# A change to a kernel

A Trainium2 kernel in Tile for eight cores. Each change is traced through the code before it is run; then its result is given, and at the end why.

## The inputs

From the reference program:

~~~python
kernel_name = 'mk_vit_tower_cls_d1_tok_img1024_r4_31c033'
~~~

The reference program's inputs, by name, type and shape, before any split over the cores:

~~~text
x: bfloat16 [64, 3, 96, 96]
cls_tok: bfloat16 [1, 1, 256]
L0_tok_W: bfloat16 [256, 768]
L0_tok_b: bfloat16 [256]
L0_tok_pos_embd: bfloat16 [1, 36, 256]
L0_attn_Wq: bfloat16 [256, 256]
L0_attn_Wk: bfloat16 [256, 256]
L0_attn_Wv: bfloat16 [256, 256]
L0_attn_Wo: bfloat16 [256, 256]
L0_ffn_gate_w: bfloat16 [16, 256]
L0_ffn_gate_bias: bfloat16 [16]
L0_ffn_w1: bfloat16 [16, 128, 256]
L0_ffn_w2: bfloat16 [16, 256, 128]
L0_ffn_w3: bfloat16 [16, 128, 256]
L0_ffn_ws1: bfloat16 [128, 256]
L0_ffn_ws2: bfloat16 [256, 128]
L0_ffn_ws3: bfloat16 [128, 256]
~~~

## The kernel

This version passes the check below.

~~~python
from contextlib import ExitStack
from concourse import mybir
BF = mybir.dt.bfloat16
F32 = mybir.dt.float32
ALU = mybir.AluOpType
ACTF = mybir.ActivationFunctionType
AX = mybir.AxisListType
TILES = [(0, 3), (3, 3), (6, 2)]
BIG = 1.0e30
def input_shard_spec():
    e = ("core_a", "core_b", "hbm")
    return {
        "x": (e, None, None, None),
        "L0_ffn_w1": (e, None, None),
        "L0_ffn_w2": (e, None, None),
        "L0_ffn_w3": (e, None, None),
    }
def kernel(tc, ins, outs):
    nc = tc.nc
    ins = {k: v[tuple(slice(None) for _ in v.shape)] for k, v in ins.items()}
    out = outs[0][:, :, :]
    x = ins["x"]
    PE, V, S, G = nc.tensor, nc.vector, nc.scalar, nc.gpsimd
    with ExitStack() as ctx:
        const = ctx.enter_context(tc.tile_pool(name="const", bufs=1))
        work = ctx.enter_context(tc.tile_pool(name="work", bufs=2))
        small = ctx.enter_context(tc.tile_pool(name="small", bufs=3))
        hpool = ctx.enter_context(tc.tile_pool(name="hp", bufs=17))
        psh = ctx.enter_context(tc.psum_pool(name="psh", bufs=1))
        psg = ctx.enter_context(tc.psum_pool(name="psg", bufs=3))
        pss = ctx.enter_context(tc.psum_pool(name="pss", bufs=2))
        def ps(shape, dt=F32):
            return psg.tile(shape, dt, name="g", tag="g")
        def ps2(shape, dt=F32):
            return pss.tile(shape, dt, name="s", tag="s")
        xs = const.tile([96, 3, 768], BF, name="xs")
        xv = x.rearrange("b c h w -> (b c h w)").rearrange("(j p f) -> p j f", j=3, p=96)
        for j in range(3):
            nc.sync.dma_start(out=xs[:, j, :], in_=xv[:, j, :])
        W_sb = const.tile([128, 2, 768], BF, name="W_sb")
        Wv_ = ins["L0_tok_W"].rearrange("(a p) d -> p a d", p=128)
        for a in range(2):
            nc.sync.dma_start(out=W_sb[:, a], in_=Wv_[:, a])
        posb = const.tile([128, 256], BF, name="posb")
        V.memset(posb[:], 0.0)
        nc.sync.dma_start(out=posb[0:1, :], in_=ins["cls_tok"][0])
        nc.sync.dma_start(out=posb[1:37, :], in_=ins["L0_tok_pos_embd"][0])
        nc.sync.dma_start(out=posb[37:38, :], in_=ins["L0_tok_b"].unsqueeze(0))
        Wq = const.tile([128, 2, 256], BF, name="Wq")
        Wk = const.tile([128, 2, 256], BF, name="Wk")
        Wv = const.tile([128, 2, 288], BF, name="Wv")
        Wo = const.tile([128, 2, 256], BF, name="Wo")
        V.memset(Wv[:, :, 256:288], 0.0)
        nc.sync.dma_start(out=Wk[:], in_=ins["L0_attn_Wk"].rearrange("(a p) d -> p a d", p=128))
        nc.sync.dma_start(out=Wq[:], in_=ins["L0_attn_Wq"].rearrange("(a p) d -> p a d", p=128))
        w13 = const.tile([128, 2, 2, 256], BF, name="w13")
        w2n = const.tile([128, 2, 2, 128], BF, name="w2n")
        nc.sync.dma_start(out=w13[:, 0], in_=ins["L0_ffn_w1"].rearrange("e i d -> i e d"))
        nc.sync.dma_start(out=w13[:, 1], in_=ins["L0_ffn_w3"].rearrange("e i d -> i e d"))
        nc.sync.dma_start(out=w2n[:], in_=ins["L0_ffn_w2"].rearrange("e (a p) i -> p e a i", p=128))
        nc.sync.dma_start(out=Wv[:, :, 0:256], in_=ins["L0_attn_Wv"].rearrange("(a p) d -> p a d", p=128))
        nc.sync.dma_start(out=Wo[:], in_=ins["L0_attn_Wo"].rearrange("(a p) d -> p a d", p=128))
        ws13 = const.tile([128, 2, 256], BF, name="ws13")
        ws2 = const.tile([128, 2, 128], BF, name="ws2")
        nc.sync.dma_start(out=ws13[:, 0], in_=ins["L0_ffn_ws1"])
        nc.sync.dma_start(out=ws13[:, 1], in_=ins["L0_ffn_ws3"])
        nc.sync.dma_start(out=ws2[:], in_=ins["L0_ffn_ws2"].rearrange("(a p) i -> p a i", p=128))
        gw = const.tile([16, 256], BF, name="gw")
        nc.sync.dma_start(out=gw[:], in_=ins["L0_ffn_gate_w"])
        gbias = const.tile([128, 16], BF, name="gbias")
        nc.sync.dma_start(out=gbias[:], in_=ins["L0_ffn_gate_bias"].partition_broadcast(128))
        ident = const.tile([128, 128], BF, name="ident")
        G.memset(ident[:], 0.0)
        G.affine_select(out=ident[:], in_=ident[:], compare_op=ALU.not_equal, fill=1.0,
                        base=0, pattern=[[-1, 128]], channel_multiplier=1)
        sel = const.tile([128, 8, 37], BF, name="sel")
        G.memset(sel[:], 0.0)
        G.affine_select(out=sel[:], in_=sel[:], compare_op=ALU.not_equal, fill=1.0,
                        base=-37, pattern=[[0, 8], [0, 37]], channel_multiplier=1)
        G.memset(sel[:, :, 0:1], 0.0)
        G.affine_select(out=sel[:], in_=sel[:], compare_op=ALU.not_equal, fill=1.0,
                        base=0, pattern=[[0, 8], [-1, 37]], channel_multiplier=1)
        patchT = const.tile([128, 6, 8, 37], BF, name="patchT")
        G.memset(patchT[:, :, :, 0:1], 0.0)
        mhalf = const.tile([128, 1], F32, name="mhalf")
        G.memset(mhalf[:], -0.5)
        hm = const.tile([128, 8], F32, name="hm")
        G.memset(hm[:], 1.0)
        G.affine_select(out=hm[:], in_=hm[:], compare_op=ALU.is_ge, fill=0.0,
                        base=0, pattern=[[-16, 8]], channel_multiplier=1)
        G.affine_select(out=hm[:], in_=hm[:], compare_op=ALU.is_ge, fill=0.0,
                        base=15, pattern=[[16, 8]], channel_multiplier=-1)
        qz = const.tile([128, 2, 8 * 111 + 148], BF, name="qz")
        V.memset(qz[:], 0.0)
        cmask = const.tile([128, 37], BF, name="cmask")
        G.memset(cmask[:], 0.0)
        G.affine_select(out=cmask[:], in_=cmask[:], compare_op=ALU.is_ge, fill=-BIG,
                        base=0, pattern=[[-1, 37]], channel_multiplier=1)
        vm = const.tile([111, 3], F32, name="vm")
        G.memset(vm[:], 1.0)
        G.affine_select(out=vm[:], in_=vm[:], compare_op=ALU.is_ge, fill=0.0,
                        base=0, pattern=[[-37, 3]], channel_multiplier=1)
        G.affine_select(out=vm[:], in_=vm[:], compare_op=ALU.is_ge, fill=0.0,
                        base=36, pattern=[[37, 3]], channel_multiplier=-1)
        rsel = const.tile([111, 3, 3, 112], BF, name="rsel")
        G.memset(rsel[:].rearrange("p r i k -> p (r i k)").bitcast(F32), 0.0)
        for r in range(3):
            for i in range(3):
                G.tensor_copy(out=rsel[:, r, i, r * 37:r * 37 + 37], in_=ident[0:111, 37 * i:37 * i + 37])
        vexp = const.tile([111, 8, 6, 3, 17], BF, name="vexp")
        G.tensor_copy(out=vexp[:, :, :, :, 16].rearrange("p b g r -> p (b g) r"),
                      in_=vm[:].unsqueeze(1).broadcast_to([111, 48, 3]))
        vz = const.tile([111, 3, 3, 304], BF, name="vz")
        V.memset(vz[:], 0.0)
        pexp, ptz = [], []
        for T in range(3):
            t = const.tile([111, 18, 37], BF, name=f"pexp{T}")
            G.memset(t[:, 16:18, :], 0.0)
            pexp.append(t)
        for T in range(3):
            t = const.tile([111, 6, 444], BF, name=f"ptz{T}")
            V.memset(t[:], 0.0)
            ptz.append(t)
        xsv = xs[:].rearrange("p j (ph wp pw) -> p j wp ph pw", ph=8, wp=6)
        xg = const.tile([96, 3, 6, 8, 16], BF, name="xg")
        for j in range(3):
            V.tensor_copy(out=xg[:, j], in_=xsv[:, j])
        pT4 = patchT[:].rearrange("p (c u) b n -> p c u b n", u=2)
        for wp in range(6):
            p = ps([128, 8, 3, 6, 2], BF)
            pf = p[:].rearrange("p b c h u -> p (b c h u)")
            for j in range(3):
                PE.transpose(pf[:, j * 96:(j + 1) * 96],
                             xg[:, j, wp].rearrange("p a b -> p (a b)"), ident[0:96, 0:96])
            for u in range(2):
                dst = pT4[:, :, u, :, 1 + wp:37:6]
                src = p[:, :, :, :, u].rearrange("p b c h -> p c b h")
                if u == 0:
                    V.tensor_copy(out=dst, in_=src)
                else:
                    S.copy(out=dst, in_=src)
        WT = const.tile([128, 6, 2, 128], BF, name="WT")
        for k0 in (0, 3):
            p = ps2([128, 3, 2, 128], BF)
            for k in range(3):
                for a in range(2):
                    PE.transpose(p[:, k, a, :], W_sb[:, a, (k0 + k) * 128:(k0 + k + 1) * 128], ident[:])
            S.copy(out=WT[:, k0:k0 + 3], in_=p[:])
        h_ps = []
        WTf = WT[:].rearrange("p k a e -> p k (a e)")
        pTf = patchT[:].rearrange("p k b n -> p k (b n)")
        sel_f = sel[:].rearrange("p b n -> p (b n)")
        for T, (b0, ni) in enumerate(TILES):
            P, t0 = ni * 37, b0 * 37
            h = psh.tile([128, 256], F32, name=f"h{T}")
            PE.matmul(h[:P, :], lhsT=sel_f[:, t0:t0 + P], rhs=posb[:], start=True, stop=False)
            for k in range(6):
                PE.matmul(h[:P, :], lhsT=pTf[:, k, t0:t0 + P], rhs=WTf[:, k, :], start=False, stop=(k == 5))
            h_ps.append(h)
        def layernorm_T(T, dst):
            b0, ni = TILES[T]
            P, t0 = ni * 37, b0 * 37
            h = h_ps[T]
            st = small.tile([128, 6], F32, name="st")
            V.bn_stats(out=st[:P], in_=h[:P, :])
            mv = small.tile([128, 2], F32, name="mv")
            V.bn_aggr(out=mv[:P], in_=st[:P])
            ve = small.tile([128, 1], F32, name="ve")
            V.tensor_scalar(out=ve[:P], in0=mv[:P, 1:2], scalar1=1e-5, scalar2=None, op0=ALU.add)
            rs = small.tile([128, 1], F32, name="rs")
            G.tensor_tensor(out=rs[:P], in0=ve[:P], in1=mhalf[:P], op=ALU.pow)
            xn = work.tile([128, 256], BF, name="xn")
            V.tensor_scalar(out=xn[:P], in0=h[:P, :], scalar1=mv[:P, 0:1], scalar2=rs[:P],
                            op0=ALU.subtract, op1=ALU.mult)
            p = ps([128, 2, 112], BF)
            for a in range(2):
                PE.transpose(p[:, a, :P], xn[:P, a * 128:(a + 1) * 128], ident[:P, :P])
            S.copy(out=dst[:, :, t0:t0 + P], in_=p[:, :, :P])
        xnT = const.tile([128, 2, 296], BF, name="xnT")
        for T in range(3):
            layernorm_T(T, xnT)
        wmine = const.tile([128, 2, 6, 128], BF, name="wmine")
        for e in range(2):
            p = ps2([128, 6, 128], BF)
            for m in range(2):
                for a in range(2):
                    PE.transpose(p[:, 2 * m + a], w13[:, m, e, a * 128:(a + 1) * 128], ident[:])
            for a in range(2):
                PE.transpose(p[:, 4 + a], w2n[:, e, a, :], ident[:])
            S.copy(out=wmine[:, e], in_=p[:])
        wall = const.tile([128, 8, 1536], BF, name="wall")
        with tc.collective(replica_groups=[list(range(8))], shared_outs=[wall[:]], sems=1) as cc:
            inc = cc.remote_dma_broadcast_einops(wall[:], wmine[:].rearrange("p e s i -> p (e s i)"),
                                                 remote_sem=cc.sems[0], repeat="R p f -> S p R f")
            cc.wait_inc(cc.sems[0], inc, acquire=[wall[:]])
        kT = const.tile([128, 2, 296], BF, name="kT")
        kexp = const.tile([128, 2, 8, 296], BF, name="kexp")
        for c in range(2):
            pk = ps([128, 296])
            for a in range(2):
                PE.matmul(pk[:], lhsT=Wk[:, a, c * 128:(c + 1) * 128], rhs=xnT[:, a, :], start=(a == 0), stop=(a == 1))
            S.copy(out=kT[:, c, :], in_=pk[:])
            for hh in (6, 7):
                S.activation(out=kexp[:, c, hh, :], in_=pk[:], func=ACTF.Copy, scale=hm[:, hh:hh + 1])
            for hh in range(6):
                eng = V if hh < 4 else G
                eng.tensor_scalar(out=kexp[:, c, hh, :], in0=kT[:, c, :], scalar1=hm[:, hh:hh + 1], scalar2=None, op0=ALU.mult)
            p = ps([128, 296])
            for a in range(2):
                PE.matmul(p[:], lhsT=Wq[:, a, c * 128:(c + 1) * 128], rhs=xnT[:, a, :], start=(a == 0), stop=(a == 1))
            for T, (b0, ni) in enumerate(TILES):
                dst = qz[:, c, b0 * 111:b0 * 111 + 148 * ni].rearrange("p (i s) -> p i s", s=148)[:, :, :37]
                S.mul(out=dst, in_=p[:, b0 * 37:(b0 + ni) * 37].rearrange("p (i t) -> p i t", t=37), mul=0.25)
        def scores(T):
            b0, ni = TILES[T]
            P, t0 = ni * 37, b0 * 37
            for c in range(2):
                s = ps2([111, 8, 37])
                sf = s[:].rearrange("p h k -> p (h k)")
                PE.matmul(sf[:P], lhsT=sel_f[:, t0:t0 + P],
                          rhs=cmask[:].unsqueeze(1).broadcast_to([128, 8, 37]), start=True, stop=False)
                for i in range(ni):
                    b = b0 + i
                    PE.matmul(sf[:P], lhsT=qz[:, c, b * 111:b * 111 + P],
                              rhs=kexp[:, c, :, b * 37:(b + 1) * 37], start=False, stop=(i == ni - 1))
                mx = small.tile([111, 8], F32, name="mx")
                V.tensor_reduce(out=mx[:P], in_=s[:P], axis=AX.X, op=ALU.max)
                sm = work.tile([111, 8, 37], F32, name="sm")
                V.tensor_tensor(out=sm[:P], in0=s[:P], in1=mx[:P].unsqueeze(2).broadcast_to([P, 8, 37]), op=ALU.subtract)
                S.activation(out=pexp[T][:P, c * 8:(c + 1) * 8, :], in_=sm[:P], func=ACTF.Exp)
        def values(T):
            b0, ni = TILES[T]
            P, t0 = ni * 37, b0 * 37
            p = ps([111, 288])
            for a in range(2):
                PE.matmul(p[:P], lhsT=xnT[:, a, t0:t0 + P], rhs=Wv[:, a, :], start=(a == 0), stop=(a == 1))
            dst = vz[:P, T].rearrange("p r f -> p (r f)")[:, :912].rearrange("p (r f) -> p r f", r=3)
            S.copy(out=dst[:, :, 0:288].rearrange("p r (g s) -> p r g s", s=48)[:, :, :, 0:16],
                   in_=p[:P].rearrange("p (g r d) -> p r g d", r=3, d=16))
            for i in range(ni):
                p = ps([111, 6, 3, 16])
                pf = p[:].rearrange("p g r d -> p (g r d)")
                for r in range(3):
                    rhs = vz[:P, T].rearrange("p r f -> p (r f)")[:, r * 288:(r + 1) * 288]
                    PE.matmul(pf, lhsT=rsel[:P, r, i, 0:111], rhs=rhs, start=(r == 0), stop=(r == 2))
                S.copy(out=vexp[:, b0 + i, :, :, 0:16], in_=p[:])
        def attend(T):
            b0, ni = TILES[T]
            P, t0 = ni * 37, b0 * 37
            pef = pexp[T][:].rearrange("p h k -> p (h k)")
            pt = ps([111, 6, 112], BF)
            for g in range(6):
                PE.transpose(pt[:, g, :P], pef[:P, g * 111:g * 111 + 111], ident[:P, :P])
            z = ptz[T]
            dst = z[:, :, :148 * ni].rearrange("p g (i s) -> p g i s", s=148)[:, :, :, :37]
            src = pt[:, :, 0:P].rearrange("p g (i t) -> p g i t", t=37)
            S.copy(out=dst[:, 0:4], in_=src[:, 0:4])
            V.tensor_copy(out=dst[:, 4:6], in_=src[:, 4:6])
            o = ps([111, 18, 17])
            of = o[:].rearrange("p h d -> p (h d)")
            for g in range(6):
                for i in range(ni):
                    PE.matmul(of[:P, g * 51:g * 51 + 51], lhsT=z[:, g, i * 111:i * 111 + P],
                              rhs=vexp[:, b0 + i, g].rearrange("p r d -> p (r d)"),
                              start=(i == 0), stop=(i == ni - 1))
            rc = small.tile([111, 16], F32, name="rc")
            V.reciprocal(out=rc[:P], in_=o[:P, 0:16, 16])
            on = work.tile([111, 16, 16], BF, name="on")
            V.tensor_tensor(out=on[:P], in0=o[:P, 0:16, 0:16], in1=rc[:P].unsqueeze(2).broadcast_to([P, 16, 16]), op=ALU.mult)
            onf = on[:].rearrange("p h d -> p (h d)")
            p = ps([128, 2, 112], BF)
            for a in range(2):
                PE.transpose(p[:, a, :P], onf[:P, a * 128:(a + 1) * 128], ident[:P, :P])
            oT = work.tile([128, 2, 111], BF, name="oT")
            S.copy(out=oT[:, :, :P], in_=p[:, :, :P])
            for a in range(2):
                PE.matmul(h_ps[T][:P, :], lhsT=oT[:, a, :P], rhs=Wo[:, a, :], start=False, stop=(a == 1), skip_group_check=True)
        x2T = const.tile([128, 2, 296], BF, name="x2T")
        for T in range(3):
            scores(T)
            values(T)
        for T in range(3):
            attend(T)
            layernorm_T(T, x2T)
        wsT = const.tile([128, 6, 128], BF, name="wsT")
        p = ps([128, 6, 128], BF)
        for m in range(2):
            for a in range(2):
                PE.transpose(p[:, 2 * m + a], ws13[:, m, a * 128:(a + 1) * 128], ident[:])
        for a in range(2):
            PE.transpose(p[:, 4 + a], ws2[:, a, :], ident[:])
        S.copy(out=wsT[:], in_=p[:])
        gT = const.tile([128, 2, 16], BF, name="gT")
        p = ps([128, 2, 16], BF)
        for a in range(2):
            PE.transpose(p[:, a], gw[:, a * 128:(a + 1) * 128], ident[:16, :16])
        S.copy(out=gT[:], in_=p[:])
        oh = const.tile([128, 16, 128], BF, name="oh")
        G.tensor_copy(out=oh[:], in_=ident[:, 0:16].unsqueeze(2).broadcast_to([128, 16, 128]))
        cT = const.tile([128, 296], BF, name="cT")
        G.memset(cT[:], 0.0)
        tie = const.tile([128, 4, 4], F32, name="tie")
        G.memset(tie[:], 1.0)
        G.affine_select(out=tie[:], in_=tie[:], compare_op=ALU.is_gt, fill=0.0,
                        base=0, pattern=[[1, 4], [-1, 4]], channel_multiplier=0)
        ob = const.tile([128, 3, 256], BF, name="ob")
        G.memset(ob[:].bitcast(F32), 0.0)
        lg = ps([128, 3, 16])
        V.memset(lg[64:128], 0.0)
        for T, (b0, ni) in enumerate(TILES):
            P, t0 = ni * 37, b0 * 37
            for a in range(2):
                PE.matmul(lg[:P, T, :], lhsT=x2T[:, a, t0:t0 + P], rhs=gT[:, a, :], start=(a == 0), stop=(a == 1))
        N = 111
        sc = const.tile([128, 3, 16], F32, name="sc")
        S.activation(out=sc[:N], in_=lg[:N], func=ACTF.Tanh, scale=0.5)
        V.tensor_scalar(out=sc[:N], in0=sc[:N], scalar1=0.5, scalar2=0.5, op0=ALU.mult, op1=ALU.add)
        sb = const.tile([128, 3, 4, 4], F32, name="sb")
        sbf = sb[:].rearrange("p t g e -> p t (g e)")
        V.tensor_tensor(out=sbf[:N], in0=sc[:N], in1=gbias[:N].unsqueeze(1).broadcast_to([N, 3, 16]), op=ALU.add)
        gs = const.tile([128, 3, 4], F32, name="gs")
        V.tensor_reduce(out=gs[:N], in_=sb[:N], axis=AX.X, op=ALU.max)
        ga = gs[:N].unsqueeze(2).broadcast_to([N, 3, 4, 4])
        gb = gs[:N].unsqueeze(3).broadcast_to([N, 3, 4, 4])
        r1 = const.tile([128, 3, 4, 4], F32, name="r1")
        r2 = const.tile([128, 3, 4, 4], F32, name="r2")
        V.tensor_tensor(out=r1[:N], in0=ga, in1=gb, op=ALU.is_gt)
        V.tensor_tensor(out=r2[:N], in0=ga, in1=gb, op=ALU.is_equal)
        V.tensor_tensor(out=r2[:N], in0=r2[:N], in1=tie[:N].unsqueeze(1).broadcast_to([N, 3, 4, 4]), op=ALU.mult)
        V.tensor_tensor(out=r1[:N], in0=r1[:N], in1=r2[:N], op=ALU.add)
        rk = const.tile([128, 3, 4], F32, name="rk")
        V.tensor_reduce(out=rk[:N], in_=r1[:N], axis=AX.X, op=ALU.add)
        keep = const.tile([128, 3, 4], F32, name="keep")
        V.tensor_scalar(out=keep[:N], in0=rk[:N], scalar1=1.5, scalar2=None, op0=ALU.is_lt)
        pen = const.tile([128, 3, 4], F32, name="pen")
        V.tensor_scalar(out=pen[:N], in0=keep[:N], scalar1=-1.0, scalar2=BIG, op0=ALU.add, op1=ALU.mult)
        sm2 = const.tile([128, 3, 16], F32, name="sm2")
        V.tensor_tensor(out=sm2[:N].rearrange("p t (g e) -> p t g e", g=4), in0=sb[:N],
                        in1=pen[:N].unsqueeze(3).broadcast_to([N, 3, 4, 4]), op=ALU.add)
        m8 = const.tile([128, 3, 8], F32, name="m8")
        rep = const.tile([128, 3, 16], F32, name="rep")
        for T in range(3):
            V.max(out=m8[:N, T, :], in_=sm2[:N, T, :])
        V.memset(m8[:N, :, 4:8], -BIG)
        for T in range(3):
            V.match_replace(out=rep[:N, T, :], in_to_replace=m8[:N, T, :], in_values=sm2[:N, T, :], imm_value=2 * BIG)
        comb = const.tile([128, 3, 16], BF, name="comb")
        V.scalar_tensor_tensor(out=rep[:N], in0=rep[:N], scalar=BIG, in1=sc[:N], op0=ALU.is_gt, op1=ALU.mult)
        V.tensor_tensor(out=comb[:N].rearrange("p t (g e) -> p t g e", g=4),
                        in0=rep[:N].rearrange("p t (g e) -> p t g e", g=4),
                        in1=keep[:N].unsqueeze(3).broadcast_to([N, 3, 4, 4]), op=ALU.mult)
        p = ps([16, 3, 112], BF)
        for T, (b0, ni) in enumerate(TILES):
            P, t0 = ni * 37, b0 * 37
            PE.transpose(p[:, T, :P], comb[:P, T, :], ident[:P, :P])
            V.tensor_copy(out=cT[0:16, t0:t0 + P], in_=p[:, T, :P])
        hts, wsrc = [], []
        def y_matmul(T, e):
            b0, ni = TILES[T]
            P, t0 = ni * 37, b0 * 37
            PE.matmul(h_ps[T][:P, :], lhsT=hts[e][:, t0:t0 + P], rhs=wsrc[e][:, 512:768],
                      start=False, stop=(e == 16), skip_group_check=True)
        for e in range(17):
            if e == 0:
                w = wsT[:].rearrange("p s i -> p (s i)")
            else:
                k = e - 1
                w = wall[:, k // 2, (k % 2) * 768:(k % 2 + 1) * 768]
            wsrc.append(w)
            p1, p3 = ps2([128, 296]), ps([128, 296])
            for a in range(2):
                PE.matmul(p1[:], lhsT=w[:, a * 128:(a + 1) * 128], rhs=x2T[:, a, :], start=(a == 0), stop=(a == 1))
            for a in range(2):
                PE.matmul(p3[:], lhsT=w[:, 256 + a * 128:256 + (a + 1) * 128], rhs=x2T[:, a, :], start=(a == 0), stop=(a == 1))
            sl = work.tile([128, 296], BF, name="sl", bufs=4)
            S.activation(out=sl[:], in_=p1[:], func=ACTF.Silu)
            ht = hpool.tile([128, 296], BF, name="ht")
            V.tensor_tensor(out=ht[:], in0=p3[:], in1=sl[:], op=ALU.mult)
            if e > 0:
                pc = ps([128, 296])
                PE.matmul(pc[:], lhsT=oh[:, e - 1, :], rhs=cT[:], start=True, stop=True)
                cb = work.tile([128, 296], BF, name="cb", bufs=4)
                S.copy(out=cb[:], in_=pc[:])
                hc = hpool.tile([128, 296], BF, name="hc")
                G.tensor_tensor(out=hc[:], in0=cb[:], in1=ht[:], op=ALU.mult)
                ht = hc
            hts.append(ht)
            if e >= 3:
                y_matmul(0, e - 3)
        for e in range(14, 17):
            y_matmul(0, e)
        for T in (1, 2):
            for e in range(17):
                y_matmul(T, e)
        oall = const.tile([128, 3, 8, 256], BF, name="oall")
        ov = out.rearrange("(r b) n d -> r (b n) d", r=8)
        with tc.collective(replica_groups=[list(range(8))], shared_outs=[oall[:]], sems=3) as cc:
            for T, (b0, ni) in enumerate(TILES):
                P, t0 = ni * 37, b0 * 37
                V.tensor_copy(out=ob[:P, T, :], in_=h_ps[T][:P, :])
                inc = cc.remote_dma_broadcast_einops(oall[:, T], ob[:, T],
                                                     remote_sem=cc.sems[T], repeat="R p f -> S p R f")
                cc.wait_inc(cc.sems[T], inc, acquire=[oall[:, T]])
        for T, (b0, ni) in enumerate(TILES):
            P, t0 = ni * 37, b0 * 37
            nc.sync.dma_start(out=ov[:, t0:t0 + P, :].rearrange("r p d -> p r d"), in_=oall[:P, T])
~~~

## The check

Each version is built for the chip and then run in the instruction-level simulator with its race detector on. The run must end, and the outputs must be finite and agree with the reference within bounds. A version can fail by a data race, a semaphore race, a deadlock, NaN or inf, wrong values, a read of memory that it has not written, or a refusal by the build. The simulator fills memory that was never written with NaN and refuses most reads of bytes that still belong to an earlier tile. Tile gives a tile its slot at its first write; tiles of one tag take their slots in the order in which the code first writes them, while other ready work may be reordered; a deadlock over slots is found when the kernel is built. The race detector takes semaphore waits and drains, with what follows from them, as order. Queue order serves between TensorE's matmuls and transposes, except in the row-tile case below; on another engine it does not order a compute instruction's write after an earlier compute instruction's read, whatever the distance. It also counts as data races, when nothing orders them, two engines on one PSUM bank and 32-partition quadrant, reads included; two matmuls from different row tiles of one tiling mode into one bank and quadrant; and two Pool instructions in which different Q7 cores both read or both write the same 16 partitions, the cores being counted from each operand's start partition. A wait on an engine's compute instruction covers its earlier compute instructions. Most reads of SBUF or PSUM bytes last written under another tensor's name are refused, padding included.

## Change 1, to the kernel above

~~~diff
--- before.py
+++ after.py
@@ -90,8 +90,6 @@
                         base=0, pattern=[[-16, 8]], channel_multiplier=1)
         G.affine_select(out=hm[:], in_=hm[:], compare_op=ALU.is_ge, fill=0.0,
                         base=15, pattern=[[16, 8]], channel_multiplier=-1)
-        qz = const.tile([128, 2, 8 * 111 + 148], BF, name="qz")
-        V.memset(qz[:], 0.0)
         cmask = const.tile([128, 37], BF, name="cmask")
         G.memset(cmask[:], 0.0)
         G.affine_select(out=cmask[:], in_=cmask[:], compare_op=ALU.is_ge, fill=-BIG,
@@ -102,25 +100,14 @@
                         base=0, pattern=[[-37, 3]], channel_multiplier=1)
         G.affine_select(out=vm[:], in_=vm[:], compare_op=ALU.is_ge, fill=0.0,
                         base=36, pattern=[[37, 3]], channel_multiplier=-1)
-        rsel = const.tile([111, 3, 3, 112], BF, name="rsel")
-        G.memset(rsel[:].rearrange("p r i k -> p (r i k)").bitcast(F32), 0.0)
-        for r in range(3):
-            for i in range(3):
-                G.tensor_copy(out=rsel[:, r, i, r * 37:r * 37 + 37], in_=ident[0:111, 37 * i:37 * i + 37])
         vexp = const.tile([111, 8, 6, 3, 17], BF, name="vexp")
         G.tensor_copy(out=vexp[:, :, :, :, 16].rearrange("p b g r -> p (b g) r"),
                       in_=vm[:].unsqueeze(1).broadcast_to([111, 48, 3]))
-        vz = const.tile([111, 3, 3, 304], BF, name="vz")
-        V.memset(vz[:], 0.0)
         pexp, ptz = [], []
         for T in range(3):
             t = const.tile([111, 18, 37], BF, name=f"pexp{T}")
             G.memset(t[:, 16:18, :], 0.0)
             pexp.append(t)
-        for T in range(3):
-            t = const.tile([111, 6, 444], BF, name=f"ptz{T}")
-            V.memset(t[:], 0.0)
-            ptz.append(t)
         xsv = xs[:].rearrange("p j (ph wp pw) -> p j wp ph pw", ph=8, wp=6)
         xg = const.tile([96, 3, 6, 8, 16], BF, name="xg")
         for j in range(3):
@@ -139,6 +126,8 @@
                     V.tensor_copy(out=dst, in_=src)
                 else:
                     S.copy(out=dst, in_=src)
+        qz = const.tile([128, 2, 8 * 111 + 148], BF, name="qz")
+        V.memset(qz[:], 0.0)
         WT = const.tile([128, 6, 2, 128], BF, name="WT")
         for k0 in (0, 3):
             p = ps2([128, 3, 2, 128], BF)
@@ -157,28 +146,35 @@
             for k in range(6):
                 PE.matmul(h[:P, :], lhsT=pTf[:, k, t0:t0 + P], rhs=WTf[:, k, :], start=False, stop=(k == 5))
             h_ps.append(h)
-        def layernorm_T(T, dst):
-            b0, ni = TILES[T]
-            P, t0 = ni * 37, b0 * 37
-            h = h_ps[T]
-            st = small.tile([128, 6], F32, name="st")
-            V.bn_stats(out=st[:P], in_=h[:P, :])
-            mv = small.tile([128, 2], F32, name="mv")
-            V.bn_aggr(out=mv[:P], in_=st[:P])
-            ve = small.tile([128, 1], F32, name="ve")
-            V.tensor_scalar(out=ve[:P], in0=mv[:P, 1:2], scalar1=1e-5, scalar2=None, op0=ALU.add)
-            rs = small.tile([128, 1], F32, name="rs")
-            G.tensor_tensor(out=rs[:P], in0=ve[:P], in1=mhalf[:P], op=ALU.pow)
-            xn = work.tile([128, 256], BF, name="xn")
-            V.tensor_scalar(out=xn[:P], in0=h[:P, :], scalar1=mv[:P, 0:1], scalar2=rs[:P],
-                            op0=ALU.subtract, op1=ALU.mult)
-            p = ps([128, 2, 112], BF)
-            for a in range(2):
-                PE.transpose(p[:, a, :P], xn[:P, a * 128:(a + 1) * 128], ident[:P, :P])
-            S.copy(out=dst[:, :, t0:t0 + P], in_=p[:, :, :P])
+        def layernorm(dst):
+            mvs, xns = [], []
+            for T, (b0, ni) in enumerate(TILES):
+                P = ni * 37
+                st = small.tile([128, 6], F32, name="st")
+                V.bn_stats(out=st[:P], in_=h_ps[T][:P, :])
+                mv = small.tile([128, 2], F32, name="mv")
+                V.bn_aggr(out=mv[:P], in_=st[:P])
+                rs = small.tile([128, 1], F32, name="rs")
+                G.tensor_scalar(out=rs[:P], in0=mv[:P, 1:2], scalar1=1e-5, scalar2=-0.5, op0=ALU.add, op1=ALU.pow)
+                mvs.append((mv, rs))
+            for T, (b0, ni) in enumerate(TILES):
+                P = ni * 37
+                mv, rs = mvs[T]
+                xn = work.tile([128, 256], BF, name="xn", bufs=3)
+                V.tensor_scalar(out=xn[:P], in0=h_ps[T][:P, :], scalar1=mv[:P, 0:1], scalar2=rs[:P],
+                                op0=ALU.subtract, op1=ALU.mult)
+                xns.append(xn)
+            for T, (b0, ni) in enumerate(TILES):
+                P, t0 = ni * 37, b0 * 37
+                p = ps([128, 2, 112], BF)
+                for a in range(2):
+                    PE.transpose(p[:, a, :P], xns[T][:P, a * 128:(a + 1) * 128], ident[:P, :P])
+                S.copy(out=dst[:, :, t0:t0 + P], in_=p[:, :, :P])
         xnT = const.tile([128, 2, 296], BF, name="xnT")
-        for T in range(3):
-            layernorm_T(T, xnT)
+        layernorm(xnT)
+        xn3 = const.tile([128, 2, 8, 3, 37], BF, name="xn3")
+        for a in range(2):
+            G.tensor_copy(out=xn3[:, a], in_=xnT[:, a].rearrange("p (b k) -> p b k", k=37).unsqueeze(2).broadcast_to([128, 8, 3, 37]))
         wmine = const.tile([128, 2, 6, 128], BF, name="wmine")
         for e in range(2):
             p = ps2([128, 6, 128], BF)
@@ -193,6 +189,10 @@
             inc = cc.remote_dma_broadcast_einops(wall[:], wmine[:].rearrange("p e s i -> p (e s i)"),
                                                  remote_sem=cc.sems[0], repeat="R p f -> S p R f")
             cc.wait_inc(cc.sems[0], inc, acquire=[wall[:]])
+        for T in range(3):
+            t = const.tile([111, 6, 444], BF, name=f"ptz{T}")
+            V.memset(t[:], 0.0)
+            ptz.append(t)
         kT = const.tile([128, 2, 296], BF, name="kT")
         kexp = const.tile([128, 2, 8, 296], BF, name="kexp")
         for c in range(2):
@@ -230,58 +230,68 @@
                 S.activation(out=pexp[T][:P, c * 8:(c + 1) * 8, :], in_=sm[:P], func=ACTF.Exp)
         def values(T):
             b0, ni = TILES[T]
-            P, t0 = ni * 37, b0 * 37
-            p = ps([111, 288])
-            for a in range(2):
-                PE.matmul(p[:P], lhsT=xnT[:, a, t0:t0 + P], rhs=Wv[:, a, :], start=(a == 0), stop=(a == 1))
-            dst = vz[:P, T].rearrange("p r f -> p (r f)")[:, :912].rearrange("p (r f) -> p r f", r=3)
-            S.copy(out=dst[:, :, 0:288].rearrange("p r (g s) -> p r g s", s=48)[:, :, :, 0:16],
-                   in_=p[:P].rearrange("p (g r d) -> p r g d", r=3, d=16))
             for i in range(ni):
+                b = b0 + i
                 p = ps([111, 6, 3, 16])
                 pf = p[:].rearrange("p g r d -> p (g r d)")
-                for r in range(3):
-                    rhs = vz[:P, T].rearrange("p r f -> p (r f)")[:, r * 288:(r + 1) * 288]
-                    PE.matmul(pf, lhsT=rsel[:P, r, i, 0:111], rhs=rhs, start=(r == 0), stop=(r == 2))
-                S.copy(out=vexp[:, b0 + i, :, :, 0:16], in_=p[:])
-        def attend(T):
-            b0, ni = TILES[T]
-            P, t0 = ni * 37, b0 * 37
-            pef = pexp[T][:].rearrange("p h k -> p (h k)")
-            pt = ps([111, 6, 112], BF)
-            for g in range(6):
-                PE.transpose(pt[:, g, :P], pef[:P, g * 111:g * 111 + 111], ident[:P, :P])
-            z = ptz[T]
-            dst = z[:, :, :148 * ni].rearrange("p g (i s) -> p g i s", s=148)[:, :, :, :37]
-            src = pt[:, :, 0:P].rearrange("p g (i t) -> p g i t", t=37)
-            S.copy(out=dst[:, 0:4], in_=src[:, 0:4])
-            V.tensor_copy(out=dst[:, 4:6], in_=src[:, 4:6])
-            o = ps([111, 18, 17])
-            of = o[:].rearrange("p h d -> p (h d)")
-            for g in range(6):
-                for i in range(ni):
-                    PE.matmul(of[:P, g * 51:g * 51 + 51], lhsT=z[:, g, i * 111:i * 111 + P],
-                              rhs=vexp[:, b0 + i, g].rearrange("p r d -> p (r d)"),
-                              start=(i == 0), stop=(i == ni - 1))
-            rc = small.tile([111, 16], F32, name="rc")
-            V.reciprocal(out=rc[:P], in_=o[:P, 0:16, 16])
-            on = work.tile([111, 16, 16], BF, name="on")
-            V.tensor_tensor(out=on[:P], in0=o[:P, 0:16, 0:16], in1=rc[:P].unsqueeze(2).broadcast_to([P, 16, 16]), op=ALU.mult)
-            onf = on[:].rearrange("p h d -> p (h d)")
-            p = ps([128, 2, 112], BF)
-            for a in range(2):
-                PE.transpose(p[:, a, :P], onf[:P, a * 128:(a + 1) * 128], ident[:P, :P])
-            oT = work.tile([128, 2, 111], BF, name="oT")
-            S.copy(out=oT[:, :, :P], in_=p[:, :, :P])
-            for a in range(2):
-                PE.matmul(h_ps[T][:P, :], lhsT=oT[:, a, :P], rhs=Wo[:, a, :], start=False, stop=(a == 1), skip_group_check=True)
+                for a in range(2):
+                    PE.matmul(pf, lhsT=xn3[:, a, b].rearrange("p r k -> p (r k)"), rhs=Wv[:, a, :],
+                              start=(a == 0), stop=(a == 1))
+                if b % 4 == 3:
+                    V.tensor_tensor(out=vexp[:, b, :, :, 0:16], in0=p[:],
+                                    in1=vm[:].unsqueeze(1).unsqueeze(3).broadcast_to([111, 6, 3, 16]), op=ALU.mult)
+                else:
+                    for r in range(3):
+                        S.activation(out=vexp[:, b, :, r, 0:16], in_=p[:, :, r, :], func=ACTF.Copy, scale=vm[:, r:r + 1])
+        def attend():
+            pts, os_, ons, oTs = [], [], [], []
+            for T, (b0, ni) in enumerate(TILES):
+                P = ni * 37
+                pef = pexp[T][:].rearrange("p h k -> p (h k)")
+                pt = ps([111, 6, 112], BF)
+                for g in range(6):
+                    PE.transpose(pt[:, g, :P], pef[:P, g * 111:g * 111 + 111], ident[:P, :P])
+                dst = ptz[T][:, :, :148 * ni].rearrange("p g (i s) -> p g i s", s=148)[:, :, :, :37]
+                src = pt[:, :, 0:P].rearrange("p g (i t) -> p g i t", t=37)
+                S.copy(out=dst[:, 0:3], in_=src[:, 0:3])
+                V.tensor_copy(out=dst[:, 3:6], in_=src[:, 3:6])
+            for T, (b0, ni) in enumerate(TILES):
+                P = ni * 37
+                o = ps([111, 18, 17])
+                of = o[:].rearrange("p h d -> p (h d)")
+                for g in range(6):
+                    for i in range(ni):
+                        PE.matmul(of[:P, g * 51:g * 51 + 51], lhsT=ptz[T][:, g, i * 111:i * 111 + P],
+                                  rhs=vexp[:, b0 + i, g].rearrange("p r d -> p (r d)"),
+                                  start=(i == 0), stop=(i == ni - 1))
+                os_.append(o)
+            for T, (b0, ni) in enumerate(TILES):
+                P = ni * 37
+                o = os_[T]
+                rc = small.tile([111, 16], F32, name="rc")
+                V.reciprocal(out=rc[:P], in_=o[:P, 0:16, 16])
+                on = work.tile([111, 16, 16], BF, name="on", bufs=3)
+                V.tensor_tensor(out=on[:P], in0=o[:P, 0:16, 0:16], in1=rc[:P].unsqueeze(2).broadcast_to([P, 16, 16]), op=ALU.mult)
+                ons.append(on)
+            for T, (b0, ni) in enumerate(TILES):
+                P = ni * 37
+                onf = ons[T][:].rearrange("p h d -> p (h d)")
+                p = ps([128, 2, 112], BF)
+                for a in range(2):
+                    PE.transpose(p[:, a, :P], onf[:P, a * 128:(a + 1) * 128], ident[:P, :P])
+                oT = work.tile([128, 2, 111], BF, name="oT", bufs=3)
+                S.copy(out=oT[:, :, :P], in_=p[:, :, :P])
+                oTs.append(oT)
+            for T, (b0, ni) in enumerate(TILES):
+                P = ni * 37
+                for a in range(2):
+                    PE.matmul(h_ps[T][:P, :], lhsT=oTs[T][:, a, :P], rhs=Wo[:, a, :], start=False, stop=(a == 1), skip_group_check=True)
         x2T = const.tile([128, 2, 296], BF, name="x2T")
         for T in range(3):
             scores(T)
             values(T)
-        for T in range(3):
-            attend(T)
-            layernorm_T(T, x2T)
+        attend()
+        layernorm(x2T)
         wsT = const.tile([128, 6, 128], BF, name="wsT")
         p = ps([128, 6, 128], BF)
         for m in range(2):
~~~

### Trace

1. The hunks in order.
- `qz` and its memset leave the setup block.
- `rsel`, `vz` and the early `ptz` memsets go; the list `ptz` stays.
- `qz` returns after the patch transposes.
- `layernorm_T` becomes `layernorm(dst)`, three loops over tiles; `ve` goes, `rs` comes from one Pool `tensor_scalar`, and `xn` takes `bufs=3`.
- New const `xn3` [128,2,8,3,37], two Pool copies.
- `ptz` is made after the first collective.
- `values` uses `xn3` and `vm`; `attend` is staged over all tiles, with `on` and `oT` at `bufs=3`.
- The calls become `attend()` and `layernorm(x2T)`.

2. Moved names: who writes first? `V.memset(qz[:], 0.0)` stands before the loop with `S.mul(out=dst, ...)` and before `scores`. `pexp, ptz = [], []` is kept, and the three appends come before `attend()` indexes `ptz[T]`. No remaining line names `rsel`, `vz` or `layernorm_T`. `mhalf` is still memset but no longer read, which asks nothing of memory.

3. `layernorm`, slot counts. `st`, `mv` and `rs` have three slots each in `small`; the first loop makes three of each, and `mvs` holds three `mv` and three `rs`. A fourth allocation occurs only in the second call, by which time the first call's readers have been written and none depends on a later allocation. `xn` has three slots, all held until the transposes. With two, the write at T=2 would only wait for the transposes of T=0's `xn`, which are written in the third loop but do not depend on it; `bufs=3` spares that wait.

4. The new Pool operand: `G.tensor_scalar(out=rs[:P], in0=mv[:P, 1:2], scalar1=1e-5, scalar2=-0.5, op0=ALU.add, op1=ALU.pow)`. All operands are F32 in SBUF, so the PSUM bar on Pool is not touched. The value is (var + 1e-5)^-0.5, as before. `mv` column 1 is written by `bn_aggr` on VectorE, a cross-engine dependence that Tile tracks. The earlier kernel ran `ALU.pow` on Pool in tensor form and two-argument `tensor_scalar` on Pool for `kexp`; the Trainium skill does not say whether the combined form is refused. The printed lines show no ground for refusal; a small doubt remains.

5. PSUM slots in `layernorm`: tag `g` with three banks, p0, p1, p2 each written by PE and read at once by `S.copy`. Rows and columns `:P` only are read. `dst` columns are 0..110, 111..221, 222..295, so all 296 columns of `xnT` are written.

6. `xn3`. The source `xnT[:, a]` becomes [128,8,37], then [128,8,1,37], broadcast to [128,8,3,37]. The output `xn3[:, a]` has the same shape, with 888 contiguous elements. Both Pool copies start at partition 0, so each Q7 core serves the same 16 partitions in both, and they write disjoint `a`. Every byte is written before `values` reads it.

7. `values`, shapes and values. For b=0, `xn3[:, a, 0]` flattens to [128,111]; output row r*37+k is token k repeated for r=0,1,2. `Wv[:, a, :]` has 288 columns, the last 32 zeroed by the kept memset. `pf` is [111,288], 1152 bytes, within one 2 KiB bank. Column g*48+r'*16+d is head 3g+r'. Needed: keep only rows with r = r'. `vm[p, r']` is 1 for 37r' ≤ p ≤ 37r'+36, else 0. For b=0, three activations use scale `vm[:, r:r+1]`, in [111,6,16], out [111,6,16]; together they fill g, r, d for that image. For b=3, and b=7 last, VectorE multiplies by `vm` broadcast to [111,6,3,16], with only one PSUM input. The products by 0 act on finite values. Same content as the old `rsel` product.

8. Does anything miss column 16? `vexp[:, :, :, :, 16]` is still filled by the Pool copy from `vm` over all eight images, and the writes of step 7 stop at 0:16. T=2 writes b=6 and 7, so images 0 to 7 are all covered; rows are all 111.

9. Collisions inside `values`: one PSUM tile p is read by ScalarE alone, or by VectorE alone, after PE. Two live tiles do not share a bank, and the next PE write into a slot waits for its release. No pair of engines meets on a bank unordered.

10. `attend`, the slot walk on tag `g`. First writes run pt0, pt1, pt2, o0, o1, o2, p0, p1, p2. pt0 is read by `S.copy` and `V.tensor_copy` in the first loop, so o0 can take its slot without depending on anything later. Could o0, o1, o2 held together block p0? Three slots hold them; `reciprocal` and the multiply read o0 before p0's first write, and those readers need only `rc` (three slots) and `on` (three). p0 gets o0's bank, and so on. `oT` has three slots, read in the last loop, with no fourth writer. No cycle forms.

11. The two copies from pt into `ptz` on ScalarE and VectorE read one bank; Tile orders two engines on one bank of a tile, as the 0:4 and 4:6 halves were. The new halves 0:3 and 3:6 cover all six g.

12. `o` groups: for each g, `start=(i == 0)` clears the bank's bits, but earlier groups are complete, and the Trainium skill's PSUM page says only bits are cleared, not data. T=2: P=74, i=1 uses columns 111..184 of `ptz`, with data at 148..184, landing at rows 37..73. The zero blocks come from the memset, whose S and V overwrites Tile orders.

13. `h_ps` accumulation: `start=False` onto the three `psh` banks, which no other tile uses, so the bits from the first chain stand. `layernorm(x2T)` reads after both `a` matmuls, and the later `y_matmul` writes follow those reads by dependence.

14. The `ptz` memsets after the collective: they touch neither `wall` nor `wmine`, nor `cc.sems[0]`; increments and waits are unchanged. Space: `rsel` (2016 B) and `vz` (5472 B) leave, `xn3` (3552 B) and a few hundred bytes of extra slots come, so use shrinks.

15. Weighing: no fault was found on any schedule. The riskiest new access is the three `o` tiles held at once on a three-slot tag, closed by `V.reciprocal` and the `on` multiply preceding p0's first write, with `on` at `bufs=3`. The residual doubt is the Pool add-then-pow form. The forecast is that the version passes.

Verdict before the run: it passes the check (chance of passing: 87 in 100).

### Result

The version was refused by the build.

~~~text
AssertionError: tensor_scalar on nc.gpsimd: op0=add and op1=pow must each be one of bypass, add, subtract, mult, max, min, is_equal, is_gt, is_ge, is_le, is_lt, the Pool engine's TENSOR_SCALAR op set (neuron-cc: NCC_IXCG966 "Instruction engine check failed (Pool)"; a bit-vector op pair is a Vector-engine-only form there, NCC_IBIR766). not_equal and the bit-vector ops run on nc.vector.tensor_scalar; divide, pow, mod and abs_max on neither engine's tensor_scalar
~~~

## Trying a fix

Steps 4 and 15 left this open as the "combined form" on Pool. The message's op0=add and op1=pow are those of the `rs` line in `layernorm`; pow is outside the set listed for `nc.gpsimd.tensor_scalar`, and the message bars it on VectorE's as well. The repair restores the VectorE add into `ve` and the Pool `tensor_tensor` with `mhalf`.

~~~diff
--- before.py
+++ after.py
@@ -155,6 +155,8 @@
                 mv = small.tile([128, 2], F32, name="mv")
                 V.bn_aggr(out=mv[:P], in_=st[:P])
+                ve = small.tile([128, 1], F32, name="ve")
+                V.tensor_scalar(out=ve[:P], in0=mv[:P, 1:2], scalar1=1e-5, scalar2=None, op0=ALU.add)
                 rs = small.tile([128, 1], F32, name="rs")
-                G.tensor_scalar(out=rs[:P], in0=mv[:P, 1:2], scalar1=1e-5, scalar2=-0.5, op0=ALU.add, op1=ALU.pow)
+                G.tensor_tensor(out=rs[:P], in0=ve[:P], in1=mhalf[:P], op=ALU.pow)
                 mvs.append((mv, rs))
             for T, (b0, ni) in enumerate(TILES):
~~~

Both patched instructions stood in the passing kernel in this form, and `mhalf` is still written before them. `ve` has three slots, each read by the Pool power of the same tile, so no slot is held by a later line; it adds three small slots while `rsel` and `vz` are gone. The build stopped at this line, so a fault in `xn3`, `values` or `attend` may still be hidden, though the walk of slots and shapes shows none. Chance of passing: 86 in 100.

The patched version passed the check.

The pass confirms the cause: with the power back in `tensor_tensor`, the build accepts `rs` and the rest of the change runs clean, though not on a chip. The patch cures the fault for the check. It gives up only the fusion: the add is again a `V.tensor_scalar` into `ve`, and `mhalf` has a reader again. The staging, `xn3` and the wider slot counts stay. No other printed line puts pow in a `tensor_scalar`.

## Why change 1 failed

The rule comes from the build message: both ops of a Pool `tensor_scalar` have to lie in that instruction's own set, whatever the data, order or shape. Before the change the power went through a different instruction, a Pool `tensor_tensor` with `mhalf` as its second operand, and the add stood alone in a VectorE `tensor_scalar`, so the power never fell under the restriction.

On a chip. The build refuses this version, so no program exists and nothing reaches a chip.

The trace in hindsight. Step 4 found the line and then let it go, judging that "The printed lines show no ground for refusal". It leaned on two precedents: `ALU.pow` in a Pool `tensor_tensor`, and a Pool `tensor_scalar` for `kexp`, which it called two-argument. The `kexp` line has `scalar2=None, op0=ALU.mult`, so it is a one-op form. Neither precedent puts pow in a `tensor_scalar`.

The printed code held a hint, though no proof: the passing kernel took two instructions and a constant tile `mhalf` of -0.5, and step 2 noted that `mhalf` had lost its only reader.

Step 14's "a few hundred bytes of extra slots" is too low: the third slots of `xn`, `on` and `oT` add 512, 512 and 444 bytes, 1468 in all. With the 3552 of `xn3` that is still less than the 7488 that `rsel` and `vz` free. Step 5's "Rows and columns `:P` only are read" is wrong for rows: `S.copy` reads all 128 rows of `p`, and the transposes write all of them.

Step 15 ranked the three held `o` tiles as the riskiest access, and its forecast of a pass was wrong. The patched version keeps those three tiles and passes, which bears out the slot walk of step 10.

To carry over. When a change moves an op into a `tensor_scalar`, alone or fused with another, check each op against that instruction's own op set on that engine. `pow` accepted in a Pool `tensor_tensor` says nothing of `tensor_scalar`, where the message bars it on both Pool and Vector.
